# Rebalancing the prologue: constant load order, high/low weight splits moved between engines, earlier first latents

A Trainium2 kernel in raw Bass, reviewed for correctness before it was run.

## The reference

~~~python
import numpy as np
import jax
import jax.numpy as jnp
def _softmax(x, axis=-1):
    return jax.nn.softmax(x, axis=axis)
def _gelu(x):
    return jax.nn.gelu(x, approximate=True)
def _silu(x):
    return jax.nn.silu(x)
def _sigmoid(x):
    return jax.nn.sigmoid(x)
def _layernorm(x, axis=-1, eps=1e-05):
    m = jnp.mean(x, axis=axis, keepdims=True)
    v = jnp.var(x, axis=axis, keepdims=True)
    return (x - m) / jnp.sqrt(v + eps)
def _scatter_add(tgt, idx, src, axis=0):
    return tgt.at[idx].add(src)
def _segment_sum(src, seg, n):
    return jax.ops.segment_sum(src, seg, n)
kernel_name = 'mk_prb_d1_jaxref_r8_18a394'
def setup_inputs(seed: int=0):
    np.random.seed(seed)
    _w = jnp.asarray
    def _L0_attn_setup():
        import jax, jax.numpy as jnp
        import numpy as np
        N_HEAD = 16
        LATENT = 32
        def _rotate_half(x):
            xe = x[..., ::2]
            xo = x[..., 1::2]
            return jnp.stack((-xo, xe), axis=-1).reshape(x.shape)
        def _rope_tables(T, latent_dim, dtype):
            inv_freq = 1.0 / 10000.0 ** (jnp.arange(0, latent_dim, 2, dtype=jnp.float32) / latent_dim)
            t = jnp.arange(T, dtype=jnp.float32)
            freqs = jnp.outer(t, inv_freq)
            cos = jnp.repeat(jnp.cos(freqs), 2, axis=-1)[:, :latent_dim]
            sin = jnp.repeat(jnp.sin(freqs), 2, axis=-1)[:, :latent_dim]
            return (cos.astype(dtype), sin.astype(dtype))
        key = jax.random.key(seed)
        ks = jax.random.split(key, 14)
        C = 128
        hd = C // N_HEAD
        L = LATENT
        s = 0.02
        return {'x': jax.random.normal(ks[0], (4, 256, C), jnp.float32), 'c_attn_w': jax.random.normal(ks[1], (3 * C, C), jnp.float32) * s, 'c_attn_b': jnp.zeros((3 * C,), jnp.float32), 'q2l_w': jax.random.normal(ks[2], (L, hd), jnp.float32) * s, 'q2l_b': jnp.zeros((L,), jnp.float32), 'kv2l_w': jax.random.normal(ks[3], (L, hd), jnp.float32) * s, 'kv2l_b': jnp.zeros((L,), jnp.float32), 'l2o_w': jax.random.normal(ks[4], (hd, L), jnp.float32) * s, 'l2o_b': jnp.zeros((hd,), jnp.float32), 'wqk_w': jax.random.normal(ks[5], (L, L), jnp.float32) * s, 'wqk_b': jnp.zeros((L,), jnp.float32), 'cproj_w': jax.random.normal(ks[6], (C, C), jnp.float32) * s, 'cproj_b': jnp.zeros((C,), jnp.float32)}
    _L0_attn_in = _L0_attn_setup()
    def _L0_ffn_setup():
        import jax, jax.numpy as jnp
        import numpy as np
        B, T, C, I, E = (4, 256, 128, 352, 7)
        def _swiglu(h, w1, w2, w3):
            return jax.nn.silu(h @ w1.T) * (h @ w3.T) @ w2.T
        key = jax.random.key(seed)
        ks = jax.random.split(key, 9)
        sc_c = 1.0 / np.sqrt(C)
        sc_i = 1.0 / np.sqrt(I)
        return {'x': jax.random.normal(ks[0], (B, T, C), jnp.float32), 'router_w': jax.random.normal(ks[1], (E, C), jnp.float32) * sc_c, 'routing_bias': jnp.zeros((E,), jnp.float32), 'sw1': jax.random.normal(ks[2], (I, C), jnp.float32) * sc_c, 'sw2': jax.random.normal(ks[3], (C, I), jnp.float32) * sc_i, 'sw3': jax.random.normal(ks[4], (I, C), jnp.float32) * sc_c, 'ew1': jax.random.normal(ks[5], (E, I, C), jnp.float32) * sc_c, 'ew2': jax.random.normal(ks[6], (E, C, I), jnp.float32) * sc_i, 'ew3': jax.random.normal(ks[7], (E, I, C), jnp.float32) * sc_c}
    _L0_ffn_in = _L0_ffn_setup()
    _d = {'L0_attn_x': _L0_attn_in['x'], 'L0_attn_c_attn_w': _L0_attn_in['c_attn_w'], 'L0_attn_c_attn_b': _L0_attn_in['c_attn_b'], 'L0_attn_q2l_w': _L0_attn_in['q2l_w'], 'L0_attn_q2l_b': _L0_attn_in['q2l_b'], 'L0_attn_kv2l_w': _L0_attn_in['kv2l_w'], 'L0_attn_kv2l_b': _L0_attn_in['kv2l_b'], 'L0_attn_l2o_w': _L0_attn_in['l2o_w'], 'L0_attn_l2o_b': _L0_attn_in['l2o_b'], 'L0_attn_wqk_w': _L0_attn_in['wqk_w'], 'L0_attn_wqk_b': _L0_attn_in['wqk_b'], 'L0_attn_cproj_w': _L0_attn_in['cproj_w'], 'L0_attn_cproj_b': _L0_attn_in['cproj_b'], 'L0_ffn_router_w': _L0_ffn_in['router_w'], 'L0_ffn_routing_bias': _L0_ffn_in['routing_bias'], 'L0_ffn_sw1': _L0_ffn_in['sw1'], 'L0_ffn_sw2': _L0_ffn_in['sw2'], 'L0_ffn_sw3': _L0_ffn_in['sw3'], 'L0_ffn_ew1': _L0_ffn_in['ew1'], 'L0_ffn_ew2': _L0_ffn_in['ew2'], 'L0_ffn_ew3': _L0_ffn_in['ew3']}
    _x0 = _d['L0_attn_x']
    _d['L0_attn_x'] = jax.random.normal(jax.random.fold_in(jax.random.key(seed), 1), (8, 512, 128), dtype=_x0.dtype)
    del _x0
    return _d
def reference(L0_attn_x, L0_attn_c_attn_w, L0_attn_c_attn_b, L0_attn_q2l_w, L0_attn_q2l_b, L0_attn_kv2l_w, L0_attn_kv2l_b, L0_attn_l2o_w, L0_attn_l2o_b, L0_attn_wqk_w, L0_attn_wqk_b, L0_attn_cproj_w, L0_attn_cproj_b, L0_ffn_router_w, L0_ffn_routing_bias, L0_ffn_sw1, L0_ffn_sw2, L0_ffn_sw3, L0_ffn_ew1, L0_ffn_ew2, L0_ffn_ew3):
    def _L0_attn_ref(x, c_attn_w, c_attn_b, q2l_w, q2l_b, kv2l_w, kv2l_b, l2o_w, l2o_b, wqk_w, wqk_b, cproj_w, cproj_b):
        import jax, jax.numpy as jnp
        import numpy as np
        N_HEAD = 16
        LATENT = 32
        def _rotate_half(x):
            xe = x[..., ::2]
            xo = x[..., 1::2]
            return jnp.stack((-xo, xe), axis=-1).reshape(x.shape)
        def _rope_tables(T, latent_dim, dtype):
            inv_freq = 1.0 / 10000.0 ** (jnp.arange(0, latent_dim, 2, dtype=jnp.float32) / latent_dim)
            t = jnp.arange(T, dtype=jnp.float32)
            freqs = jnp.outer(t, inv_freq)
            cos = jnp.repeat(jnp.cos(freqs), 2, axis=-1)[:, :latent_dim]
            sin = jnp.repeat(jnp.sin(freqs), 2, axis=-1)[:, :latent_dim]
            return (cos.astype(dtype), sin.astype(dtype))
        B, T, C = x.shape
        H = N_HEAD
        hd = C // H
        L = q2l_w.shape[0]
        qkv = x @ c_attn_w.T + c_attn_b
        q, k, v = jnp.split(qkv, 3, axis=2)
        def heads(t):
            return t.reshape(B, T, H, hd).transpose(0, 2, 1, 3)
        q, k, v = (heads(q), heads(k), heads(v))
        q_lat = q @ q2l_w.T + q2l_b
        k_lat = k @ kv2l_w.T + kv2l_b
        v_lat = v @ kv2l_w.T + kv2l_b
        cos, sin = _rope_tables(T, L, x.dtype)
        cos = cos[None, None]
        sin = sin[None, None]
        q_lat = q_lat * cos + _rotate_half(q_lat) * sin
        k_lat = k_lat * cos + _rotate_half(k_lat) * sin
        q_for_k = q_lat @ wqk_w.T + wqk_b
        att = jnp.einsum('bhql,bhkl->bhqk', q_for_k, k_lat) * L ** (-0.5)
        causal = jnp.tril(jnp.ones((T, T), dtype=bool))
        att = jnp.where(causal[None, None], att, -jnp.inf)
        att = jax.nn.softmax(att, axis=-1)
        y_lat = jnp.einsum('bhqk,bhkl->bhql', att, v_lat)
        y = y_lat @ l2o_w.T + l2o_b
        y = y.transpose(0, 2, 1, 3).reshape(B, T, C)
        return y @ cproj_w.T + cproj_b
    def _L0_ffn_ref(x, router_w, routing_bias, sw1, sw2, sw3, ew1, ew2, ew3):
        import jax, jax.numpy as jnp
        import numpy as np
        B, T, C, I, E = (4, 256, 128, 352, 7)
        def _swiglu(h, w1, w2, w3):
            return jax.nn.silu(h @ w1.T) * (h @ w3.T) @ w2.T
        b, t, c = x.shape
        shared_out = _swiglu(x, sw1, sw2, sw3)
        logits = jnp.clip(x @ router_w.T + routing_bias, -50.0, 50.0)
        probs = jax.nn.sigmoid(logits)
        num_switched = 1
        topk_probs, topk_idx = jax.lax.top_k(probs, num_switched)
        topk_probs = jnp.clip(topk_probs, 1e-08, 1.0 - 1e-08)
        xf = x.reshape(-1, c)
        sel = topk_idx.reshape(-1)
        p = topk_probs.reshape(-1)
        switched = jnp.zeros_like(xf)
        n_experts = ew1.shape[0]
        for e in range(n_experts):
            y = _swiglu(xf, ew1[e], ew2[e], ew3[e])
            w = jnp.where(sel == e, p, 0.0)
            switched = switched + w[:, None] * y
        switched = switched.reshape(b, t, c)
        total_weight = 0.5 + topk_probs.sum(axis=-1)
        total_weight = jnp.clip(total_weight[..., None] + 1e-08, 0.5, 2.0)
        return 0.5 / total_weight * shared_out + switched / total_weight
    x = L0_attn_x
    xn = _layernorm(x, axis=-1)
    x = x + _L0_attn_ref(xn, L0_attn_c_attn_w, L0_attn_c_attn_b, L0_attn_q2l_w, L0_attn_q2l_b, L0_attn_kv2l_w, L0_attn_kv2l_b, L0_attn_l2o_w, L0_attn_l2o_b, L0_attn_wqk_w, L0_attn_wqk_b, L0_attn_cproj_w, L0_attn_cproj_b) + _L0_ffn_ref(xn, L0_ffn_router_w, L0_ffn_routing_bias, L0_ffn_sw1, L0_ffn_sw2, L0_ffn_sw3, L0_ffn_ew1, L0_ffn_ew2, L0_ffn_ew3)
    return x
_drawn_inputs = setup_inputs
def setup_inputs(seed=0):
    import zlib
    import numpy as np
    out = dict(_drawn_inputs(seed))
    spreads = {'L0_attn_c_attn_b': (0.0, 0.8),
     'L0_attn_q2l_b': (0.0, 2.0),
     'L0_attn_kv2l_b': (0.0, 0.8),
     'L0_attn_l2o_b': (0.0, 0.304),
     'L0_attn_wqk_b': (0.0, 2.0),
     'L0_attn_cproj_b': (0.0, 0.1),
     'L0_ffn_routing_bias': (0.0, 0.1)}
    factors = {'L0_attn_c_attn_w': 8.0,
     'L0_attn_q2l_w': 8.0,
     'L0_attn_kv2l_w': 8.0,
     'L0_attn_l2o_w': 8.0,
     'L0_attn_wqk_w': 8.0}
    for name, (base, spread) in spreads.items():
        noise = np.random.default_rng([zlib.crc32(name.encode()), seed]).standard_normal(out[name].shape)
        drawn = base * np.exp(spread * noise) if base else spread * noise
        out[name] = jnp.asarray(drawn.astype(out[name].dtype))
    for name, factor in factors.items():
        out[name] = (out[name] * factor).astype(out[name].dtype)
    return out
~~~

## The kernel before

This version passed the check below.

Parts that the change does not touch are left out, as marked.

~~~python
import numpy as np
import concourse.bass as bass
from concourse import mybir
from contextlib import ExitStack
from dataclasses import dataclass
F32 = mybir.dt.float32
F32R = mybir.dt.float32r
BF16 = mybir.dt.bfloat16
I32 = mybir.dt.int32
U32 = mybir.dt.uint32
ALU = mybir.AluOpType
ACT = mybir.ActivationFunctionType
AX = mybir.AxisListType
B, T, C = 8, 512, 128
H = 16
HD = C // H
L = 32
I = 352
E = 7
P = 128
N = B * T
NT = N // P
HG = P // L
G_PER_PAIR = H // HG
PAIRS = B // 2
PT = 2 * T
QT = T // P
STEPS = PAIRS * H
GROUPS = STEPS // HG
SLOTS = 5
SBANKS = 3
KROWS = 3 * L
SROWS = KROWS + 2
VW = HD + 1
VB = H + 2
PW = [T - P * j for j in range(QT)]
PCOLS = T + P
IC = [P, P, I - 2 * P]
TC = 512
TT = TC // P
CHUNKS = N // TC
CW = C + 2
ROWS_FIRST = 9
SCATTER_AT = tuple(range(1, 20))
YRING = 4
ETILES = NT + E - 1
ETABLE = ETILES + 2
MASKED = -3.0e38
SCALE = float(L) ** -0.5
FIRST, LAST = 0, STEPS + 4
XRES_AT = (12, 16)
W13_AT = {56: (0, 1), 57: (1, 2), 58: (2, 3), 59: (3, 4), 60: (4, 6), 61: (6, 7)}
W13_PART = {e: k for k, es in enumerate(W13_AT.values()) for e in range(*es)}
TENSOR_ORDER = ('SSTSTTTSSTSTSTST', 'SSSTTTSTSTTSSSTT')
MAX_T_AT, PROJECT_AT, YT_AT, LATENT_AT, SUMS_AT, OUT_AT = ((4, 3), ((6, 16), (4, 16)), (8, 14), (12, 13),
                                                           (1, 9), (6, 5))
VALUE_GROUPS = (3, 3, 2)
VALUES_AT = {(0, 5): ((2, True, False),),
# ... lines 59 to 61 left out
MAX_LOW_AT, OUT_ADD_AT, ROPE_AT, SUMS_USED_AT = (2, 2), (3, 3), ((5, 8), (2, 8)), 5
MAX_HIGH_AT, Y_COPY_AT, YT_COPY_AT, HIGH_K_AT, HIGH_Q_AT = (1, 0), (1, 6), 4, ((4, 6), (3, 3)), (6, 6)
START_BANKS = {('F', 0): 7,
# ... lines 65 to 122 left out
START_PROJECTIONS = 6
XL, XV = 5, 3
XW = ETABLE // XL
KH, KL, QH, QL = range(4)
OUT_SEMS = 4
SHARE = 2
# ... lines 129 to 134 left out
EARLY, EARLY_W = columns(ident=P, wvr=VB * HD)
FOLD, FOLD_W = columns(oproj=G_PER_PAIR * C, kvT=G_PER_PAIR * C, cprojT=C, cproj_b=C, cbv=C, out_b=1, kvb=1,
                       router_b=E, rank=E, tri=P, ones=P, thresh=NT, tileno=ETABLE, ids=NT)
SHARED, SHARED_W = columns(wq1=2 * C, b1=2, w13s=2 * I, w2s=3 * C)
LATE, LATE_W = columns(cosr=T, sinr=T, mask=T, wqk=P, wqk_b=1, lat_b=4)
# ... lines 140 to 158 left out
def shape_constants():
# ... lines 160 to 169 left out
    return {
# ... lines 171 to 174 left out
        "cosr": np.tile(cos, (HG, 1)).astype(np.float32),
        "sinr": np.tile(sin * sign, (HG, 1)).astype(np.float32),
# ... lines 177 to 182 left out
def build(nc, d, out):
    ctx = ExitStack()
    with ctx:
        def keep(name, shape, dt):
            return ctx.enter_context(nc.sbuf_tensor(name, shape, dt))
        def sem(name):
            return ctx.enter_context(nc.semaphore(name))
        def under(*parts):
            with ExitStack() as below:
                return [below.enter_context(nc.sbuf_tensor(*part)) for part in parts]
        bank = [ctx.enter_context(nc.psum_tensor(f"bank{i}", [P, 512], F32)) for i in range(8)]
        latent = nc.dram_tensor("latent", [2, 2, C, N], F32, kind="Internal").ap()
        sorted_x = nc.dram_tensor("sorted_x", [ETABLE * P, CW], F32, kind="Internal").ap()
# ... lines 196 to 201 left out
        with attn_stack:
            def sb(name, shape, dt):
                return attn_stack.enter_context(nc.sbuf_tensor(name, shape, dt))
# ... lines 205 to 222 left out
            with nc.Block() as block:
# ... lines 224 to 231 left out
                @block.gpsimd
                def _(pool):
                    first.gpsimd(pool)
                    second.gpsimd(pool)
# ... lines 236 to 291 left out
def prologue(nc, d, bank, sem, early, tile_expert, const_row, wout, wl2, v_all, late, stk, dkq, latent, sorted_x, out,
             base_out, minus, turns, ones_set, g1_ready, g1_used, later):
    tmp = ExitStack()
    with tmp:
        def sb(name, shape, dt):
            return tmp.enter_context(nc.sbuf_tensor(name, shape, dt))
# ... lines 298 to 353 left out
        early_in, fold_in, shared_in, late_in, wl2_in = (sem("early_in"), sem("fold_in"), sem("shared_in"),
                                                         sem("late_in"), sem("wl2_in"))
        pad_in, pad_out = sem("pad_in"), sem("pad_out")
        stats_ready, mean_ready, var_ready, inverted = (sem("stats_ready"), sem("mean_ready"), sem("var_ready"),
# ... lines 358 to 364 left out
        v_clear, ids_set = sem("v_clear"), sem("ids_set")
        wq_high, wq_low, ws_high, ws_low = sem("wq_high"), sem("wq_low"), sem("ws_high"), sem("ws_low")
        wl_high, wl_low = sem("wl_high"), sem("wl_low")
        xc_high, xc_low = sem("xc_high"), sem("xc_low")
        qk_ready, qk_high, qk_low = sem("qk_ready"), sem("qk_high"), sem("qk_low")
        latent_out, stk_set = sem("latent_out"), [sem(f"stk_set{G}") for G in range(3)]
# ... lines 371 to 380 left out
        VG = 3
        VGROUPS = [list(range(NT))[k:k + VG] for k in range(0, NT, VG)]
        def groups_of(s):
            return [j for j, ts in enumerate(VGROUPS) if ts[-1] // TT == s]
        PIECES = [(k, f, ab) for k in range(2) for f in range(2) for ab in range(2)]
        XT, VBK, HB, QB, FB = bank[0:2], bank[2:4], bank[0:4], bank[4:6], bank[7]
# ... lines 387 to 401 left out
        def store_base(c):
            nc.sync.wait_ge(so_added, c + 1)
            nc.sync.dma_start(out[TC * c:TC * (c + 1), :].rearrange("(t p) c -> p t c", p=P),
                              x[:, c, :, :]).then_inc(base_out[c % OUT_SEMS], 16)
        def store_latents(c):
            nc.sync.wait_ge(qk_high, 2 * c + 2)
            nc.sync.wait_ge(qk_low, 2 * c + 2)
            for hl, tile in enumerate((qkH, qkL)):
                nc.sync.dma_start(latent[hl, :, :, TC * c:TC * (c + 1)].rearrange("k c n -> c k n"), tile[:].bitcast(F32)
                                  ).then_inc(latent_out, 16)
        def split_product(out_, wH, wL, aH, aL):
# ... lines 413 to 415 left out
        def shared_hidden(c, k):
            u = 3 * c + k
            if k == 0:
                nc.tensor.wait_ge(xc_low, c + 1)
            for half in range(2):
                claim(("H", u % 2, half), (sh_gate, u + 1))
                cols = slice(half * I + P * k, half * I + P * k + IC[k])
                last = split_product(HB[2 * (u % 2) + half][0:IC[k], :], w13sH[:, cols], w13sL[:, cols],
                                     xcH[:, c % 2, :], xcL[:, c % 2, :])
            last.then_inc(sh_ready, 1)
        def project(n):
# ... lines 427 to 430 left out
            into = claim(("P", n), (fb_used, n + 1))
            nc.tensor.matmul(into[:], wl2[:, 2 * k + ab, :], stk[:, 0, k, T * f:T * (f + 1)], start=True, stop=True
                             ).then_inc(fb_ready, 1)
        def query_product(f):
# ... lines 435 to 437 left out
        def next_group(n):
# ... lines 439 to 442 left out
            half = n // 2 % 2
            nc.tensor.matmul(into[:], wl2[:, kd, :], stk[:, 1, 1 - n // 4, T * half:T * (half + 1)],
                             start=True, stop=True).then_inc(g1_ready, 1)
        def shared_out(c):
# ... lines 447 to 454 left out
        def latent_low(c, k):
            nc.vector.wait_ge(qk_high, 2 * c + k + 1)
            nc.vector.scalar_tensor_tensor(qkL[:, k, :], QB[k][:], b1[:, k:k + 1],
                                           qkH[:, k, :].bitcast(F32), ALU.add, ALU.subtract
                                           ).then_inc(qk_low, 1)
        def shared_gate(c, k):
# ... lines 461 to 500 left out
        def set_ones():
            nc.sync.wait_ge(xc_low, CHUNKS)
            nc.sync.wait_ge(minus_set, 1)
            nc.sync.wait_ge(k0_low, 2)
# ... lines 505 to 514 left out
        def low_key(f):
            half = slice(T * f, T * (f + 1))
            nc.gpsimd.wait_ge(k0_high, f + 1)
            nc.gpsimd.tensor_tensor(dkq[:, KL, 0, half], tk1[:, half], dkq[:, KH, 0, half].bitcast(F32),
                                    ALU.subtract).then_inc(k0_low, 1)
        def low_query(f):
            half = slice(T * f, T * (f + 1))
            nc.gpsimd.wait_ge(q0_full, f + 1)
            nc.gpsimd.tensor_tensor(dkq[:, QL, 0, half], tq2[:, half], dkq[:, QH, 0, half].bitcast(F32),
                                    ALU.subtract).then_inc(q0_low, 1)
        def high(c):
            if c >= 2:
                nc.scalar.wait_ge(sh_ready, 3 * (c - 1))
                nc.scalar.wait_ge(qk_ready, 2 * (c - 1))
            nc.scalar.copy(xcH[:, c % 2, :], xnT[:, TC * c:TC * (c + 1)]).then_inc(xc_high, 1)
        def latent_high(c, k):
            if c and k == 0:
                nc.scalar.wait_ge(latent_out, 32 * c)
            nc.scalar.wait_ge(qk_ready, 2 * c + k + 1)
            nc.scalar.activation(qkH[:, k, :], QB[k][:], ACT.Identity, bias=b1[:, k:k + 1]).then_inc(qk_high, 1)
        def negative_exp():
            nc.scalar.wait_ge(l_clipped, 1)
            nc.scalar.activation(pr[:], lg[:], ACT.Exp, scale=-1.0).then_inc(neg_exp, 1)
        def shared_silu(c, k):
            u = 3 * c + k
            nc.scalar.wait_ge(sh_ready, u + 1)
# ... lines 541 to 543 left out
        def key_high(f):
            half = slice(T * f, T * (f + 1))
            nc.scalar.wait_ge(k0_added, f + 1)
            nc.scalar.copy(dkq[:, KH, 0, half], tk1[:, half]).then_inc(k0_high, 1)
        def query_high(f):
            half = slice(T * f, T * (f + 1))
            nc.scalar.wait_ge(q0_ready, f + 1)
            nc.scalar.activation(dkq[:, QH, 0, half], home["Q", f][:], ACT.Identity, bias=wqk_b).then_inc(q0_high, 1)
        def query_full(f):
            half = slice(T * f, T * (f + 1))
            nc.scalar.activation(tq2[:, half], home["Q", f][:], ACT.Identity, bias=wqk_b).then_inc(q0_full, 1)
        def latents(c, k):
            if c and k == 0:
                nc.tensor.wait_ge(xc_low, c + 1)
            if c:
                claim(("L", k), (qk_low, 2 * c + k + 1))
            split_product(QB[k][:], wq1H[:, k, :], wq1L[:, k, :], xcH[:, c % 2, :], xcL[:, c % 2, :]
                          ).then_inc(qk_ready, 1)
        def const_products():
            nc.tensor.wait_ge(wout_copied, 1)
            claim(("F", 0), (const_copied, 1))
            nc.tensor.matmul(FB[:, 3 * C:4 * C], o_rep[:], cprojT, start=True, stop=False,
                             skip_group_check=True)
            nc.tensor.matmul(FB[:, 3 * C:4 * C], cbv, wout[:], start=False, stop=True,
                             skip_group_check=True).then_inc(const_ready, 1)
        def prefix():
            nc.tensor.wait_ge(onehot_ready, 1)
            claim(("F", 1), (pos_ready, 1))
            nc.tensor.matmul(FB[:, 0:E * NT], tri, oh[:].rearrange("p e t -> p (e t)"), start=True, stop=True,
                             skip_group_check=True)
            nc.tensor.matmul(FB[:, 2 * P:2 * P + E * NT], ones, oh[:].rearrange("p e t -> p (e t)"),
                             start=True, stop=True, skip_group_check=True).then_inc(prefix_ready, 1)
        def sync(sp):
            for i in range(CHUNKS):
                sp.dma_start(x[:, i, :, :], X3[:, TT * i:TT * (i + 1), :]).then_inc(x_in[i], 16)
                if i == 0:
                    sp.dma_start(fold[:], d["fold"]).then_inc(fold_in, 16)
            sp.dma_start(shared[:], d["shared"]).then_inc(shared_in, 16)
            sp.dma_start(pad[:], d["pad"]).then_inc(pad_in, 16)
            sp.dma_start(wl2_raw[:], d["wl2"]).then_inc(wl2_in, 16)
            sp.dma_start(late[:], d["late"]).then_inc(late_in, 16)
            sp.wait_ge(pad_in, 16)
            for i in range(ETABLE // 4):
                sp.dma_start(sorted_x[4 * P * i:4 * P * (i + 1), :].rearrange("(p a) c -> p a c", p=P),
                             pad[:]).then_inc(pad_out, 16)
            store_latents(0)
            store_latents(1)
            load_latents(0)
            store_base(0)
            store_latents(2)
            store_latents(3)
            load_latents(1)
            store_latents(4)
            store_latents(5)
# ... lines 598 to 605 left out
            store_base(3)
            later.fill(3)
            store_base(4)
            store_base(5)
            later.send_maxima(0)
            store_latents(7)
            store_base(6)
            store_base(7)
            later.last_ones()
        def gpsimd(pool):
            nc.gpsimd.memset(v_all[:, :, :, HD], 1.0).then_inc(v_clear, 1)
            nc.gpsimd.memset(minus, -1.0).then_inc(minus_set, 1)
            for s in range(CHUNKS):
                pool.wait_ge(rstd_ready, s + 1)
                for k in range(TT - SHARE, TT):
                    t = TT * s + k
                    nc.gpsimd.tensor_scalar(xn[:, t, 0:C], x[:, s, k, :], rstd[:, t:t + 1], shift[:, t:t + 1],
                                            ALU.mult, ALU.add).then_inc(xn_shared, 1)
            pool.wait_ge(fold_in, 16)
            nc.gpsimd.tensor_copy(xn[:, :, C + 1], ids).then_inc(ids_set, 1)
            pool.wait_ge(ws_high, 1)
            nc.gpsimd.tensor_tensor(w13sL[:], w13s, w13sH[:].bitcast(F32), ALU.subtract).then_inc(ws_low, 1)
            pool.wait_ge(pos_ready, 1)
            pool.wait_ge(weights_set, 1)
            pool.wait_ge(ids_set, 1)
            pool.wait_ge(pad_out, 16 * (ETABLE // 4))
            scatter(1)
            scatter(1)
            add_query(0)
            add_query(1)
            scatter(1)
            scatter(1)
            scatter(1)
            scatter(1)
            scatter(1)
            add_key(0)
            scatter(1)
            scatter(1)
            low_query(0)
            add_key(1)
# ... lines 646 to 662 left out
        def scalar(act):
# ... lines 664 to 673 left out
            def copy_transposed(s):
                act.wait_ge(xt_ready, TT * (s + 1))
                nc.scalar.copy(xnT[:, TC * s:TC * (s + 1)], XT[s % 2][:]).then_inc(xt_copied, 1)
            def copy_values(j):
                ts = VGROUPS[j]
                act.wait_ge(v_ready, j + 1)
                act.wait_ge(v_clear, 1)
                rows = v_all[:, ts[0]:ts[-1] + 1, :, :].rearrange("p t b w -> p (t b) w")
                nc.scalar.copy(rows[:, :, 0:HD], VBK[j % 2][:, 0:len(ts) * VB * HD].rearrange("p (a w) -> p a w", w=HD)
                               ).then_inc(v_copied, 1)
            root(0)
            normalise(0)
            root(1)
            for s in range(CHUNKS):
                if s + 1 < CHUNKS:
                    normalise(s + 1)
                if s + 2 < CHUNKS:
                    root(s + 2)
                copy_transposed(s)
                if s:
                    for j in groups_of(s - 1):
                        copy_values(j)
                if s == 3:
                    act.wait_ge(shared_in, 16)
                    nc.scalar.copy(w13sH[:], w13s).then_inc(ws_high, 1)
                if s == 4:
                    nc.scalar.copy(wq1H[:].rearrange("p k c -> p (k c)"), wq1).then_inc(wq_high, 1)
                if s == 5:
                    high(0)
                if s == 6:
                    act.wait_ge(wl2_in, 16)
                    nc.scalar.copy(wl2[:], wl2_raw[:]).then_inc(wl_high, 1)
            for j in groups_of(CHUNKS - 1):
                copy_values(j)
            high(1)
            negative_exp()
            latent_high(0, 0)
            shared_silu(0, 0)
            latent_high(0, 1)
            shared_silu(0, 1)
            shared_silu(0, 2)
            shared_silu(1, 0)
            shared_silu(1, 1)
            latent_high(1, 0)
            latent_high(1, 1)
            high(2)
            shared_silu(1, 2)
            shared_silu(2, 0)
            shared_silu(2, 1)
            shared_silu(2, 2)
            high(3)
            high(4)
            latent_high(2, 0)
            latent_high(2, 1)
            shared_silu(3, 0)
            latent_high(3, 0)
            shared_silu(3, 1)
            latent_high(3, 1)
            high(5)
            shared_silu(3, 2)
            shared_silu(4, 0)
            shared_silu(4, 1)
            latent_high(4, 0)
            latent_high(4, 1)
            shared_silu(4, 2)
            high(6)
            query_high(0)
            query_full(0)
            query_high(1)
            query_full(1)
            shared_silu(5, 0)
            latent_high(5, 0)
            latent_high(5, 1)
            shared_silu(5, 1)
            shared_silu(5, 2)
            key_high(0)
            high(7)
            key_high(1)
            latent_high(6, 0)
            latent_high(6, 1)
            shared_silu(6, 0)
            shared_silu(6, 1)
            shared_silu(6, 2)
            later.high_k(1, 0)
            latent_high(7, 0)
            latent_high(7, 1)
            shared_silu(7, 0)
            shared_silu(7, 1)
            later.high_k(1, 1)
            shared_silu(7, 2)
            later.high_q(1, 0)
            later.full_q(1, 0)
# ... lines 766 to 771 left out
        def tensor(pe):
# ... lines 773 to 782 left out
            def values(s):
                for j in groups_of(s):
# ... lines 785 to 787 left out
                    for k, t in enumerate(VGROUPS[j]):
                        w = VB * HD
                        last = nc.tensor.matmul(VBK[j % 2][:, w * k:w * (k + 1)], xnT[:, P * t:P * (t + 1)], wvr,
                                                start=True, stop=True, skip_group_check=True)
                    last.then_inc(v_ready, 1)
            def fold_heads():
                pe.wait_ge(fold_in, 16)
                for g in range(G_PER_PAIR):
                    last = nc.tensor.matmul(FB[:, 0:C], oproj[:, g, :], kvT[:, g, :], start=(g == 0),
                                            stop=(g == G_PER_PAIR - 1), skip_group_check=True)
                last.then_inc(m1_ready, 1)
            def fold_bias():
                pe.wait_ge(m1_copied, 1)
                for g in range(G_PER_PAIR):
                    last = nc.tensor.matmul(FB[:, C:C + 1], oproj[:, g, :], kvb, start=(g == 0),
                                            stop=(g == G_PER_PAIR - 1), skip_group_check=True)
                last.then_inc(o_ready, 1)
            def fold_out():
                pe.wait_ge(o_spread, 2)
                nc.tensor.matmul(FB[:, 2 * C:3 * C], m1T[:], cprojT, start=True, stop=True,
                                 skip_group_check=True).then_inc(wout_ready, 1)
            FOLDS = {0: fold_heads, 4: fold_bias, 6: fold_out}
            pe.wait_ge(early_in, 16)
            for s in range(CHUNKS):
                transposes(s)
                if s:
                    values(s - 1)
                if s in FOLDS:
                    FOLDS[s]()
            pe.wait_ge(wq_low, 1)
            pe.wait_ge(xc_low, 1)
            for k in range(2):
                latents(0, k)
            values(CHUNKS - 1)
            pe.wait_ge(xt_copied, CHUNKS)
            pe.wait_ge(v_copied, len(VGROUPS))
            pe.wait_ge(ws_low, 1)
            shared_hidden(0, 0)
            const_products()
            shared_hidden(0, 1)
            latents(1, 0)
            shared_hidden(0, 2)
            shared_hidden(1, 0)
            shared_hidden(1, 1)
            latents(1, 1)
            shared_hidden(1, 2)
            shared_out(0)
            shared_hidden(2, 0)
            prefix()
            latents(2, 0)
            shared_hidden(2, 1)
            shared_hidden(2, 2)
            latents(2, 1)
            shared_out(1)
            latents(3, 0)
            project(0)
            project(1)
            shared_out(2)
            shared_hidden(3, 0)
            shared_hidden(3, 1)
            latents(3, 1)
            shared_hidden(3, 2)
            project(2)
            project(3)
            project(4)
            latents(4, 0)
            shared_hidden(4, 0)
            shared_hidden(4, 1)
            shared_hidden(4, 2)
            latents(4, 1)
            shared_out(3)
            query_product(0)
            query_product(1)
            project(5)
            shared_hidden(5, 0)
            latents(5, 0)
            latents(5, 1)
            shared_hidden(5, 1)
            project(6)
# ... lines 867 to 870 left out
            next_group(2)
            latents(6, 0)
            shared_out(4)
            latents(6, 1)
            shared_hidden(6, 0)
            next_group(3)
# ... lines 877 to 880 left out
            next_group(4)
            latents(7, 0)
            latents(7, 1)
            shared_hidden(7, 1)
            later.scores(0, 0)
# ... lines 886 to 915 left out
        def vector(dve):
# ... lines 917 to 929 left out
            def inverse(s):
# ... lines 931 to 933 left out
                dve.wait_ge(inverted, s + 1)
                nc.vector.scalar_tensor_tensor(shift[:, cols], mv[:, cols, 0], -1.0, rstd[:, cols], ALU.mult,
                                               ALU.mult).then_inc(rstd_ready, 1)
            def fold_heads():
                dve.wait_ge(m1_ready, 1)
                nc.vector.tensor_copy(m1T[:], FB[:, 0:C]).then_inc(m1_copied, 1)
            def fold_bias():
                dve.wait_ge(o_ready, 1)
                nc.vector.tensor_tensor(o_col[:], FB[:, C:C + 1], out_b, ALU.add).then_inc(o_spread, 1)
                dve.wait_ge(o_spread, 1)
                nc.vector.tensor_scalar(o_rep[:], ones, o_col[:, 0:1], None, ALU.mult).then_inc(o_spread, 1)
            def fold_out():
                dve.wait_ge(wout_ready, 1)
                nc.vector.tensor_copy(wout[:], FB[:, 2 * C:3 * C]).then_inc(wout_copied, 1)
            def fold_const():
                dve.wait_ge(const_ready, 1)
                nc.vector.tensor_tensor(const_row[:], FB[:, 3 * C:4 * C], cproj_b, ALU.add
                                        ).then_inc(const_copied, 1)
            FOLDS = {3: fold_heads, 7: fold_bias}
            norm_stats(0)
            inverse(0)
            norm_stats(1)
            for s in range(1, CHUNKS):
                if s + 1 < CHUNKS:
                    norm_stats(s + 1)
                inverse(s)
                if s in FOLDS:
                    FOLDS[s]()
            dve.wait_ge(wq_high, 1)
            nc.vector.tensor_tensor(wq1L[:].rearrange("p k c -> p (k c)"), wq1,
                                    wq1H[:].rearrange("p k c -> p (k c)").bitcast(F32), ALU.subtract
                                    ).then_inc(wq_low, 1)
            chained = [0]
            def chain(ins):
                chained[0] += 1
                ins.then_inc(routed, 1)
                dve.wait_ge(routed, chained[0])
            def clip_logits():
                dve.wait_ge(v_copied, len(VGROUPS))
                chain(nc.vector.tensor_tensor(lg[:], v_all[:, :, H, 0:E].rearrange("p t e -> p e t"),
                                              router_b.unsqueeze(2).to_broadcast([P, E, NT]), ALU.add))
                nc.vector.tensor_scalar(lg[:], lg[:], -50.0, 50.0, ALU.max, ALU.min).then_inc(l_clipped, 1)
            def probabilities():
                dve.wait_ge(neg_exp, 1)
                chain(nc.vector.tensor_scalar(pr[:], pr[:], 1.0, None, ALU.add))
                chain(nc.vector.reciprocal(pr[:], pr[:]))
            def best_probability():
                chain(nc.vector.tensor_reduce(pm[:], pr[:].rearrange("p e t -> p t e"), AX.X, ALU.max))
                chain(nc.vector.tensor_tensor(oh[:], pr[:], pm[:].unsqueeze(1).to_broadcast([P, E, NT]),
                                              ALU.is_equal))
# ... lines 984 to 1006 left out
            def count_tiles():
                nc.vector.memset(before[:, 0:1], 0.0)
                chain(nc.vector.tensor_copy(before[:, 1:E], cum[:, 0:E - 1, NT - 1]))
                chain(nc.vector.tensor_tensor(cnt[:], cum[:, :, NT - 1], before[:], ALU.subtract))
                chain(nc.vector.tensor_tensor(lg[:], cnt[:].unsqueeze(2).to_broadcast([P, E, NT]),
                                              thresh.unsqueeze(1).to_broadcast([P, E, NT]), ALU.is_gt))
            def first_tiles():
                chain(nc.vector.tensor_reduce(nt_e[:], lg[:], AX.X, ALU.add))
                chain(nc.vector.tensor_tensor_scan(end_e[:], nt_e[:], nt_e[:], 0.0, ALU.add, ALU.bypass))
                chain(nc.vector.tensor_tensor(off_e[:], end_e[:], nt_e[:], ALU.subtract))
                chain(nc.vector.scalar_tensor_tensor(off_e[:], off_e[:], float(P), before[:], ALU.mult,
                                                     ALU.subtract))
            def rank_in_expert():
                chain(nc.vector.tensor_tensor(cum[:], cum[:], tot[:], ALU.subtract))
                chain(nc.vector.tensor_tensor(cum[:].rearrange("p e t -> p (e t)"),
                                              cum[:].rearrange("p e t -> p (e t)"), FB[:, 0:E * NT], ALU.add))
# ... lines 1023 to 1044 left out
                if (c, place) == (1, 0):
                    total_weight()
                if (c, place) == (1, 1):
                    token_weights()
                if (c, place) == (1, 2):
                    count_tokens()
                if (c, place) == (1, 3):
                    count_tiles()
                if (c, place) == (2, 0):
                    first_tiles()
                if (c, place) == (2, 1):
                    rank_in_expert()
                if (c, place) == (2, 2):
                    slot_of_expert()
                if (c, place) == (2, 3):
                    token_slots()
                if (c, place) == (3, 0):
                    tiles_of_experts()
            def low(c):
                dve.wait_ge(xc_high, c + 1)
                nc.vector.tensor_tensor(xcL[:, c % 2, :], xnT[:, TC * c:TC * (c + 1)],
                                        xcH[:, c % 2, :].bitcast(F32), ALU.subtract).then_inc(xc_low, 1)
            low(0)
            fold_out()
            clip_logits()
            dve.wait_ge(wl_high, 1)
            nc.vector.tensor_tensor(wl2[L:2 * L, :, :], wl2_raw[L:2 * L, :, :], wl2[L:2 * L, :, :].bitcast(F32),
                                    ALU.subtract).then_inc(wl_low, 1)
            low(1)
            latent_low(0, 0)
            latent_low(0, 1)
            shared_gate(0, 0)
            shared_gate(0, 1)
            fold_const()
            shared_gate(0, 2)
            route(0, 0)
            route(0, 1)
            shared_gate(1, 0)
            route(0, 2)
            route(0, 3)
            latent_low(1, 0)
            shared_gate(1, 1)
            latent_low(1, 1)
            low(2)
            route(1, 0)
            route(1, 1)
# ... lines 1091 to 1095 left out
            shared_add(0)
            low(3)
            shared_gate(2, 1)
            shared_gate(2, 2)
            low(4)
            latent_low(2, 0)
            latent_low(2, 1)
# ... lines 1103 to 1113 left out
            shared_gate(3, 1)
            low(5)
            route(2, 3)
            shared_gate(3, 2)
# ... lines 1118 to 1132 left out
            next_rope(0)
            low(6)
            next_rope(1)
            low(7)
            shared_add(4)
            latent_low(6, 0)
# ... lines 1139 to 1181 left out
        return (Programs(sync, gpsimd, scalar, tensor, vector),
                Given(xc_low, latent_out, stk_set, k0_low, q0_full, q0_low, sh_gate, so_added, qk_low, rows_first,
                      row_sorted, minus_set, scatter, store_latents, store_base, readers))
def attention(nc, d, bank, sem, sb, early, late, wout, wl2, v_all, stk, turns, dkq, expert_weights, latent, tile_expert,
# ... lines 1186 to 1189 left out
    KQ = sb("KQ", [P, SLOTS, 2, PT], F32R)
# ... lines 1191 to 1214 left out
    S = bank[0:SBANKS]
    ST = bank[SBANKS:SBANKS + 2]
    Y, PA, M = bank[5], bank[6], bank[7]
# ... lines 1218 to 1239 left out
    XT, YE, GT = bank[4], bank[5], bank[6:8]
# ... lines 1241 to 1276 left out
    NORMAL = {"J": 6, "W": 7}
# ... lines 1278 to 1292 left out
    def high_maxima(m):
        nc.scalar.wait_ge(mxT_ready, m + 1)
        if m >= 2:
            nc.scalar.wait_ge(mx_in[m % 2], 32 * (m // 2))
        nc.scalar.copy(mxT[:, m % 2, 0, :], mx_bank(m)).then_inc(mxT_high, 1)
    def low_maxima(m):
        nc.vector.wait_ge(mxT_high, m + 1)
        nc.vector.tensor_tensor(mxT[:, m % 2, 1, :], mx_bank(m), mxT[:, m % 2, 0, :].bitcast(F32),
                                ALU.subtract).then_inc(mxT_copied, 1)
    def clear_values():
        nc.vector.wait_ge(*readers[5])
# ... lines 1304 to 1349 left out
    def low_k(G, f):
        half = slice(T * f, T * (f + 1))
        nc.gpsimd.wait_ge(kh_ready, 2 * (G - 1) + f + 1)
        nc.gpsimd.tensor_tensor(dkq[:, KL, G % 2, half], tk1[:, half], dkq[:, KH, G % 2, half].bitcast(F32),
                                ALU.subtract).then_inc(kl_ready, 1)
    def low_q(G, f):
        half = slice(T * f, T * (f + 1))
        nc.gpsimd.wait_ge(qf_ready, 2 * (G - 1) + f + 1)
        nc.gpsimd.tensor_tensor(dkq[:, QL, G % 2, half], tq2[:, half], dkq[:, QH, G % 2, half].bitcast(F32),
                                ALU.subtract).then_inc(ql_ready, 1)
    def high_k(G, f):
        half = slice(T * f, T * (f + 1))
# ... lines 1362 to 1364 left out
        if G >= 2 and f == 0:
            for m in range(HG * (G - 2), HG * (G - 1)):
                nc.scalar.wait_ge(filled[m % SLOTS], 48 * (m // SLOTS + 1))
        nc.scalar.copy(dkq[:, KH, G % 2, half], tk1[:, half]).then_inc(kh_ready, 1)
    def load_latents(G, r):
        pair, g = G // G_PER_PAIR, G % G_PER_PAIR
# ... lines 1371 to 1461 left out
    def gpsimd(pool):
        WORK = {(0, 0): (add_q, 1, 1),
# ... lines 1464 to 1476 left out
        for n in range(FIRST, LAST):
# ... lines 1478 to 1480 left out
            for slot in range(QT):
                if 0 <= n < STEPS:
                    pool.wait_ge(exp_done, 8 * n + 2 * slot + 2)
                    step = min(PW[slot], PCOLS - PW[slot])
                    diag = prob[:, n % 4, slot, 0:2 * step].rearrange("p (b k) -> p b k", b=2)[:, :, 0:P]
# ... lines 1486 to 1488 left out
                turn(n, slot)
        pool.wait_ge(mixed_out, 16 * (PAIRS + 1))
        for t in range(ETILES):
            pool.wait_ge(tokens_ready, t // XW + 1)
            pool.wait_ge(ye_copied, t + 1)
            if t >= 2:
                pool.wait_ge(scattered[t % 2], 16 * (t // 2))
            pool.indirect_dma_start(out, bass.IndirectOffsetOnAxis(token[:, t:t + 1], 0), ye[:, t % YRING, :],
                                    None, compute_op=ALU.add).then_inc(scattered[t % 2], 16)
        for i in range(2):
            pool.wait_ge(scattered[i], 16 * (ETILES // 2))
    def scalar(act):
        def load_residual(pair, f):
# ... lines 1502 to 1506 left out
        def copy_xT(t):
            act.wait_ge(xsT_ready, t + 1)
            if t >= 2:
                act.wait_ge(h_ready, t - 1)
            nc.scalar.copy(xsH[:, t % 2, :], XT[:, P * (t % 2):P * (t % 2 + 1)]).then_inc(xs_high, 1)
        def silu(t):
            act.wait_ge(h_ready, t + 1)
# ... lines 1514 to 1531 left out
        for n in range(FIRST, LAST):
# ... lines 1533 to 1558 left out
            for i in range(9):
# ... lines 1560 to 1563 left out
                if (n % 2, i) == Y_COPY_AT and pair is not None and row_sums(pair * 2 + 5) is not None:
                    act.wait_ge(pv_done, pair + 1)
                    group = row_sums(pair * 2 + 5)
                    if group:
                        act.wait_ge(z_ready, group)
                    nc.scalar.copy(ysb[:], Y[:]).then_inc(y_copied, 1)
                pair, f = turn_part(n)
                if i == YT_COPY_AT and pair is not None:
# ... lines 1572 to 1604 left out
    def tensor(pe):
# ... lines 1606 to 1694 left out
        for n in range(FIRST, LAST):
# ... lines 1696 to 1702 left out
            for at in range(len(kinds) + 1):
# ... lines 1704 to 1720 left out
                if (n % 2, at) == SUMS_AT and group is not None:
                    pe.wait_ge(y_copied, group + 1)
                    m_free()
                    Z = M[:].rearrange("p (b q c) -> p q b c", b=2, q=QT)
# ... lines 1725 to 1771 left out
    def vector(dve):
        def low_xT(t):
# ... lines 1774 to 1776 left out
            nc.vector.tensor_tensor(xsL[:, t % 2, :], XT[:, P * (t % 2):P * (t % 2 + 1)],
                                    xsH[:, t % 2, :].bitcast(F32), ALU.subtract).then_inc(xs_low, 1)
        def split_expert(e):
            if e == 0:
# ... lines 1781 to 1787 left out
        SPLIT = {(62, 2): 0, (62, 4): 1, (62, 6): 2, (63, 1): 3, (63, 3): 4, (63, 5): 5, (64, 1): 6}
        for n in range(FIRST, LAST):
            G, part = chunk(n)
            for i in range(9):
# ... lines 1792 to 1808 left out
                if i == SUMS_USED_AT and group is not None:
                    batches, head, size = group_heads(group)
                    Z = M[:].rearrange("p (a c) -> p a c", c=L)[:, :, 0:size * VW].rearrange(
# ... lines 1812 to 1868 left out
def kernel(L0_attn_x, L0_attn_c_attn_w, L0_attn_c_attn_b, L0_attn_q2l_w, L0_attn_q2l_b, L0_attn_kv2l_w,
# ... lines 1870 to 1896 left out
    arrays = {
        "x": a(L0_attn_x).reshape(N, C),
        "early": packed(EARLY, EARLY_W, ident=k["ident"], wvr=wvr),
        "fold": packed(FOLD, FOLD_W, oproj=oproj, kvT=kvT, cprojT=a(L0_attn_cproj_w).T,
                       cproj_b=np.broadcast_to(a(L0_attn_cproj_b), (P, C)),
                       cbv=np.broadcast_to(cb[2 * C:][place][:, None], (C, P)), out_b=np.tile(a(L0_attn_l2o_b), H),
                       kvb=np.tile(kv2lb, HG), router_b=np.broadcast_to(a(L0_ffn_routing_bias), (P, E)),
# ... lines 1904 to 1907 left out
        "late": packed(LATE, LATE_W, cosr=k["cosr"], sinr=k["sinr"], mask=k["mask"],
                       wqk=block_diagonal(wqk.T, HG), wqk_b=np.tile(a(L0_attn_wqk_b), HG),
                       lat_b=np.stack([np.tile(z, HG) for z in (q2lb, q2lb[swap], kv2lb, kv2lb[swap])], axis=1)),
        "wl2": np.tile(kinds, (3, 1, 1)),
# ... lines 1912 to 1917 left out
    d = {k[3:]: nc.dram_tensor(k, z.shape, mybir.dt.from_np(z.dtype), kind="ExternalInput").ap()
         for k, z in arrays.items()}
    out = nc.dram_tensor("out_0", (N + 2 * P, C), F32, kind="ExternalOutput").ap()
# ... lines 1921 to 1924 left out
~~~

## The change

The change shortens the start of the prologue. The `fold` load moves behind three input chunks so the layer norm of chunks 1 and 2 can start sooner. The ScalarE copies that make the rounded halves of `w13s`, `wq1` and `wl2` move to GpSimd and VectorE. Chunk 0's high and low halves, and its two latent products, are then issued inside the chunk loop, and the fold products and ScalarE's first activations are reordered to match.

~~~diff
--- before.py
+++ after.py
@@ -575,9 +575,9 @@
                              start=True, stop=True, skip_group_check=True).then_inc(prefix_ready, 1)
         def sync(sp):
             for i in range(CHUNKS):
                 sp.dma_start(x[:, i, :, :], X3[:, TT * i:TT * (i + 1), :]).then_inc(x_in[i], 16)
-                if i == 0:
+                if i == 2:
                     sp.dma_start(fold[:], d["fold"]).then_inc(fold_in, 16)
             sp.dma_start(shared[:], d["shared"]).then_inc(shared_in, 16)
             sp.dma_start(pad[:], d["pad"]).then_inc(pad_in, 16)
             sp.dma_start(wl2_raw[:], d["wl2"]).then_inc(wl2_in, 16)
@@ -620,12 +620,18 @@
                 for k in range(TT - SHARE, TT):
                     t = TT * s + k
                     nc.gpsimd.tensor_scalar(xn[:, t, 0:C], x[:, s, k, :], rstd[:, t:t + 1], shift[:, t:t + 1],
                                             ALU.mult, ALU.add).then_inc(xn_shared, 1)
+                if s == 3:
+                    pool.wait_ge(shared_in, 16)
+                    nc.gpsimd.tensor_copy(w13sH[:], w13s).then_inc(ws_high, 1)
+                if s == 5:
+                    pool.wait_ge(ws_high, 1)
+                    nc.gpsimd.tensor_tensor(w13sL[:], w13s, w13sH[:].bitcast(F32), ALU.subtract).then_inc(ws_low, 1)
             pool.wait_ge(fold_in, 16)
             nc.gpsimd.tensor_copy(xn[:, :, C + 1], ids).then_inc(ids_set, 1)
-            pool.wait_ge(ws_high, 1)
-            nc.gpsimd.tensor_tensor(w13sL[:], w13s, w13sH[:].bitcast(F32), ALU.subtract).then_inc(ws_low, 1)
+            pool.wait_ge(wl2_in, 16)
+            nc.gpsimd.tensor_copy(wl2[:], wl2_raw[:]).then_inc(wl_high, 1)
             pool.wait_ge(pos_ready, 1)
             pool.wait_ge(weights_set, 1)
             pool.wait_ge(ids_set, 1)
             pool.wait_ge(pad_out, 16 * (ETABLE // 4))
@@ -692,26 +698,18 @@
                 copy_transposed(s)
                 if s:
                     for j in groups_of(s - 1):
                         copy_values(j)
-                if s == 3:
-                    act.wait_ge(shared_in, 16)
-                    nc.scalar.copy(w13sH[:], w13s).then_inc(ws_high, 1)
                 if s == 4:
-                    nc.scalar.copy(wq1H[:].rearrange("p k c -> p (k c)"), wq1).then_inc(wq_high, 1)
-                if s == 5:
                     high(0)
-                if s == 6:
-                    act.wait_ge(wl2_in, 16)
-                    nc.scalar.copy(wl2[:], wl2_raw[:]).then_inc(wl_high, 1)
             for j in groups_of(CHUNKS - 1):
                 copy_values(j)
             high(1)
+            latent_high(0, 0)
+            latent_high(0, 1)
+            shared_silu(0, 0)
+            shared_silu(0, 1)
             negative_exp()
-            latent_high(0, 0)
-            shared_silu(0, 0)
-            latent_high(0, 1)
-            shared_silu(0, 1)
             shared_silu(0, 2)
             shared_silu(1, 0)
             shared_silu(1, 1)
             latent_high(1, 0)
@@ -805,20 +803,21 @@
             def fold_out():
                 pe.wait_ge(o_spread, 2)
                 nc.tensor.matmul(FB[:, 2 * C:3 * C], m1T[:], cprojT, start=True, stop=True,
                                  skip_group_check=True).then_inc(wout_ready, 1)
-            FOLDS = {0: fold_heads, 4: fold_bias, 6: fold_out}
+            FOLDS = {2: fold_heads, 5: fold_bias, 6: fold_out}
             pe.wait_ge(early_in, 16)
             for s in range(CHUNKS):
                 transposes(s)
                 if s:
                     values(s - 1)
                 if s in FOLDS:
                     FOLDS[s]()
-            pe.wait_ge(wq_low, 1)
-            pe.wait_ge(xc_low, 1)
-            for k in range(2):
-                latents(0, k)
+                if s == 6:
+                    pe.wait_ge(wq_low, 1)
+                    pe.wait_ge(xc_low, 1)
+                    for k in range(2):
+                        latents(0, k)
             values(CHUNKS - 1)
             pe.wait_ge(xt_copied, CHUNKS)
             pe.wait_ge(v_copied, len(VGROUPS))
             pe.wait_ge(ws_low, 1)
@@ -948,9 +947,13 @@
             def fold_const():
                 dve.wait_ge(const_ready, 1)
                 nc.vector.tensor_tensor(const_row[:], FB[:, 3 * C:4 * C], cproj_b, ALU.add
                                         ).then_inc(const_copied, 1)
-            FOLDS = {3: fold_heads, 7: fold_bias}
+            def low(c):
+                dve.wait_ge(xc_high, c + 1)
+                nc.vector.tensor_tensor(xcL[:, c % 2, :], xnT[:, TC * c:TC * (c + 1)],
+                                        xcH[:, c % 2, :].bitcast(F32), ALU.subtract).then_inc(xc_low, 1)
+            FOLDS = {4: fold_heads, 7: fold_bias}
             norm_stats(0)
             inverse(0)
             norm_stats(1)
             for s in range(1, CHUNKS):
@@ -958,12 +961,17 @@
                     norm_stats(s + 1)
                 inverse(s)
                 if s in FOLDS:
                     FOLDS[s]()
-            dve.wait_ge(wq_high, 1)
-            nc.vector.tensor_tensor(wq1L[:].rearrange("p k c -> p (k c)"), wq1,
-                                    wq1H[:].rearrange("p k c -> p (k c)").bitcast(F32), ALU.subtract
-                                    ).then_inc(wq_low, 1)
+                if s == 5:
+                    dve.wait_ge(shared_in, 16)
+                    nc.vector.tensor_copy(wq1H[:].rearrange("p k c -> p (k c)"), wq1).then_inc(wq_high, 1)
+                if s == 6:
+                    dve.wait_ge(wq_high, 1)
+                    nc.vector.tensor_tensor(wq1L[:].rearrange("p k c -> p (k c)"), wq1,
+                                            wq1H[:].rearrange("p k c -> p (k c)").bitcast(F32), ALU.subtract
+                                            ).then_inc(wq_low, 1)
+                    low(0)
             chained = [0]
             def chain(ins):
                 chained[0] += 1
                 ins.then_inc(routed, 1)
@@ -1059,13 +1067,8 @@
                 if (c, place) == (2, 3):
                     token_slots()
                 if (c, place) == (3, 0):
                     tiles_of_experts()
-            def low(c):
-                dve.wait_ge(xc_high, c + 1)
-                nc.vector.tensor_tensor(xcL[:, c % 2, :], xnT[:, TC * c:TC * (c + 1)],
-                                        xcH[:, c % 2, :].bitcast(F32), ALU.subtract).then_inc(xc_low, 1)
-            low(0)
             fold_out()
             clip_logits()
             dve.wait_ge(wl_high, 1)
             nc.vector.tensor_tensor(wl2[L:2 * L, :, :], wl2_raw[L:2 * L, :, :], wl2[L:2 * L, :, :].bitcast(F32),
~~~

## The check

The check is the build for the chip, then a run in the instruction-level simulator with its race detector on. The run must end, and the outputs must be finite and agree with the reference within bounds. The ways it can end:

A. it passes
B. a data race: two accesses to the same memory (SBUF, PSUM or DRAM) that nothing orders, a PSUM bank conflict among them
C. a semaphore race: a wait that different increments can meet, or an increment or clear that is not ordered with a wait and can change what the wait sees
D. deadlock or hang: instructions wait on each other for ever, whether the build finds the cycle, the simulator stops, or the run times out
E. NaN or inf turns up in an output or on the way
F. wrong values: finite, but they differ from the reference by more than the check allows
G. a read of memory that was never written or still holds another tile's data, or an access out of bounds
H. the build refuses the kernel: no space, an operand or instruction that the hardware rules do not allow, or a check of the builder such as low-precision accumulation
I. the chip stops the program with an error

## The review, before the run

**Cross-engine waits (deadlock).** This is the main risk, because new waits now sit inside three of the four interleaved chunk loops.

- PE `fold_heads` moves to s=2 and needs only `fold_in`, a DMA with no wait ahead of it.
- VectorE copies the result at s=4 (`m1_ready`). PE s=2 needs `normalise(2)`, the Pool share of chunk 2, and ScalarE's copies of chunks 0 and 1. These rest on `inverse(2)` and, through `root(3)`, on `norm_stats(3)`, both issued at VectorE s=2.
- PE `fold_bias` at s=5 waits `m1_copied`, given at VectorE s=4.
- PE `fold_out` at s=6 waits `o_spread` 2 from VectorE s=7. That step needs `root(7)` at ScalarE s=5, which follows `normalise(6)`. Both depend on `inverse(6)` and `norm_stats(7)`, which stand first in VectorE s=6.
- VectorE s=6 now blocks in `low(0)` on `xc_high` 1, from `high(0)` at the end of ScalarE s=4. That step needs `rstd_ready` 6 and `norm_stats(6)`, both from VectorE s=5, and PE s=4. No cycle.
- PE `latents(0, k)` at s=6 waits `wq_low` and `xc_low`, both from VectorE s=6.
- From PE, ScalarE s=6 needs only `transposes(6)` and `values(5)`, which precede `fold_out` on PE.

**After the loop.**
- ScalarE runs `high(1)`, then the two `latent_high(0, k)`, for which `qk_ready` 2 is already due.
- `shared_silu(0, 0)` and `(0, 1)` need `sh_ready` 1 and 2. PE reaches both after `v_copied` 11 and `ws_low`, and the second also after `wout_copied`. None of these waits on the later `negative_exp`.
- `negative_exp` needs `l_clipped`, which VectorE gives before `low(1)`.
- `shared_hidden(0, 2)` needs `latents(1, 0)`, hence `xc_low` 2 and `qk_low` 1. ScalarE has supplied the inputs for both.
- VectorE waits `wl_high`. Pool gives it after its loop, `fold_in` and `wl2_in`, and before `pos_ready`.

**Lost waits on inputs.** ScalarE no longer waits on `shared_in`, yet `latent_high` reads `b1` from that tile. Order remains: VectorE `dve.wait_ge(shared_in, 16)`, then `wq_high`, `wq_low`, PE, and `qk_ready` to ScalarE. PE's view of `shared` goes through Pool's wait and `ws_low`. VectorE's read of `wl2_raw` goes through `wl_high`, after Pool waited `wl2_in`. VectorE reads `out_b`, `ones` and `router_b` only after `o_ready`, which follows PE's `fold_in` wait.

**Same-engine reads after writes.**
- Pool waits `ws_high` before forming `w13sL`.
- VectorE waits `wq_high` before `wq1L`.
- `high(0)` reads the `xnT` chunk that ScalarE wrote at s=0. By s=4 ScalarE has waited `xt_ready` 20. The two-bank rotation of `XT` implies that PE had already seen chunk 0 copied, though the body of `transposes` is omitted.
- `wl2[L:2 * L]` is rewritten only after Pool's full copy.

**PSUM.**
- `QB` is banks 4 and 5; `XT` and `VBK` use 0 to 3 and `FB` uses 7. The early latents therefore share no bank with the loop.
- The `c == 0` latents make no `claim`, so the claim order is unchanged.
- In bank 7, PE and VectorE alternate through `m1_ready`, `m1_copied`, `o_ready`, `o_spread`, `wout_ready` and `wout_copied`.

**Semaphore counts.** `ws_high`, `wq_high` and `wl_high` each keep a single increment; only the engine changes. `xc_high`, `xc_low`, `qk_ready` and `qk_high` still advance in chunk order.

**Shapes, dtypes and numerics.** The copies keep their operands: 704 columns for `w13s`, 256 for `wq1`. Pool and VectorE already wrote low parts into the same pairs of tiles, so an output of this kind is not new to them. The low half is taken from the rounded high half actually stored, so a rounding difference between engines largely cancels.

**Least trust.** `w13sL`, `wq1H`, `wq1L` and `xcL` are written earlier than before, and the allocation lines are not shown. If one of them shared bytes with layer-norm scratch through `under`, a race would follow. Nothing visible says so. The exits from the prologue still follow `xc_low`, `wl_low` and the products.

Chances: A 87%, B 5%, C 1%, D 3%, E 0.5%, F 1.5%, G 0.5%, H 1%, I 0.5%.

Forecast: A

## The result

The version passed the check. It also gave the right result on a Trainium2 chip.

## Which parts matter

Each of these was run through the same check:

- the change without its part at lines 624 to 705 (from `pool.wait_ge(fold_in, 16)`) of the kernel before: failed with a data race ("RaceCondition: Single-core race (core 0) / WRITE(wq1H) without proper synchronization with prior op WRITE(wq1H) which is DVE instruction #77, but this WRITE is only synchronized with DVE instructions through #76. / Prior Instruction I-10714 : DVE TensorCopy wait:S[shared_in]>=16 out=[dt.float32r@wq1H_set:[[256, 128], [1, 256]]] in=[dt.float32@shared_set:[[1346, 128], [1, 256]]]  update:S[wq_high]++1")
- the change without its part at lines 809 to 820 (from `FOLDS = {0: fold_heads, 4: fold_bias, 6: fold_out}`) of the kernel before: passed the check
- the change without its part at lines 962 to 1067 (from `dve.wait_ge(wq_high, 1)`) of the kernel before: deadlocked ("DeadlockException: Deadlock detected! / simulate(): machine quiescent with 18 timeline(s) still parked — deadlock: /   core 0 I-10737: parked on SemWait { wait: SyncWait { sync_type: semaphore, id: 144, ant_name: Some("wq_high"), wait_mode: sem_ge_imm, wait_value: Some(1), wait_reg: None }, receive_overhead_ns: 7 }")

## Why

**One copy and one increment per move.** The change moves the copy that fills `wq1H` from ScalarE (`if s == 4`) to VectorE (`if s == 5`). VectorE waits `dve.wait_ge(wq_high, 1)` at s=6 and then forms `wq1L`. Two runs with a part left out show that both halves of the move are needed.

- Without the part at lines 624 to 705, ScalarE keeps its old copy while VectorE has the new one. `wq1H` then has two writers that nothing orders. The check reported "WRITE(wq1H) without proper synchronization with prior op WRITE(wq1H)", the prior one being the VectorE copy with `wait:S[shared_in]>=16`.
- Without the part at lines 962 to 1067, ScalarE's copy is gone and VectorE's is not there. In code order VectorE finishes its chunk loop and then stands at the old `dve.wait_ge(wq_high, 1)`. No shown line that remains increments `wq_high`, so this waiter has no holder. PE's `pe.wait_ge(wq_low, 1)` at s=6 waits behind it. The tool named a wait on `wq_high` for value 1.

`w13sH` with `ws_high` and `wl2` with `wl_high` move in the same way, from ScalarE to GpSimd, in one part. Each copy still stands once in the shown lines, with one shown increment; VectorE's later rewrite of `wl2[L:2 * L, :, :]` still waits `wl_high`.

**The new waits inside the loops close no cycle.**
- `low(0)` at VectorE s=6 waits `xc_high` 1. It comes from `high(0)` at ScalarE s=4, which stands behind `normalise(5)`, `root(6)` and PE's chunk 4. VectorE's part of these, `inverse(5)` and `norm_stats(6)`, is issued by s=5.
- PE s=6 runs `fold_out` after `transposes(6)` and `values(5)`; it waits `o_spread` 2. VectorE gives that at s=7, after its s=6 work. That work needs nothing from PE s=6.
- PE then waits `wq_low` and `xc_low`, both already issued by VectorE at s=6.

The margin is small. With `high(0)` at ScalarE s=6 it would stand behind `normalise(7)`. If that waits for chunk 7's `rstd_ready`, VectorE would have to pass `low(0)` first, and the two would block each other. This slip was not run, and the body of `normalise` is left out.

**The PE reordering is optional for correctness.** Without the part at lines 809 to 820 the check passed. The old `FOLDS = {0: fold_heads, 4: fold_bias, 6: fold_out}` tolerates the later `fold` load, because `fold_heads` itself has `pe.wait_ge(fold_in, 16)`. The late position of `latents(0, k)` works too.

**The wait on `shared` moves with its reader.** ScalarE's `act.wait_ge(shared_in, 16)` used to stand ahead of VectorE's read of `wq1`, through `wq_high`. VectorE now has `dve.wait_ge(shared_in, 16)` and Pool has `pool.wait_ge(shared_in, 16)`. ScalarE's later read of `b1` is ordered through `wq_high`, `wq_low` and `qk_ready`. Without VectorE's wait, its copy would read `shared` with no shown wait ordering it after the DMA (not run).

**`wl_high` comes before the wait on `pos_ready`.** Pool copies `wl2` and only then executes `pool.wait_ge(pos_ready, 1)`. VectorE waits `wl_high` before its first `route` call. If `pos_ready` comes from that routing, the opposite order on Pool would deadlock. This was not run, and the increment of `pos_ready` is left out.

**PSUM.** `QB` is banks 4 and 5. The loop uses `XT` (0, 1), `VBK` (2, 3) and `FB` (7). `HB` covers banks 0 to 3, but `shared_hidden(0, 0)` still follows the waits for `xt_copied` 8 and `v_copied` 11.

**Not settled.** The allocations and the waits in `transposes`, `normalise` and `root` are left out. That no earlier write lands unordered on shared bytes, and that `high(0)` sees chunk 0 of `xnT`, is shown by the passing run and not by a visible line.

## On a chip

This version gave the right result on a Trainium2 chip, so what stays open is timing that the chip run may not have met. The Trainium skill's page "VectorE: DVE Perf Modes" says a same-engine read after write on VectorE is not safe without a semaphore or an intervening instruction; the code keeps `dve.wait_ge(wq_high, 1)` before `wq1L`. It also keeps `pool.wait_ge(ws_high, 1)` before `w13sL`, on GpSimd, which that statement does not cover.

## The review in hindsight

The forecast was right. The deciding steps were the trip-by-trip walk of the four loops ("That step needs `rstd_ready` 6 and `norm_stats(6)`, both from VectorE s=5, and PE s=4. No cycle.") and the count "`ws_high`, `wq_high` and `wl_high` each keep a single increment; only the engine changes." The runs with parts left out bear out the second: with a second writer `wq1H` raced, and with none the wait on `wq_high` never ended.

One weakness is of emphasis. The review gave that count a single line and put its least trust in shared bytes under allocations that are left out. A visible place where a half-made edit breaks the kernel was the pairing of the removed ScalarE copies with the added ones, as the two failing runs show for `wq1H`. The remark that a rounding difference between engines "largely cancels" was argued from the code only; the passing check and the chip run show that the outputs are right, not how far the difference cancels.

## What to carry to other kernels

When a producer moves from one engine to another, check that the old write and its increment are gone and that the new write, with the increments its waiters count, stands in their place. Here a leftover writer gave a data race, and a missing one gave a wait that nothing could meet. Where a wait is pulled into interleaved loops, list for each engine which trip gives the semaphore and what stands ahead of it in that trip.
